# Splitting the last output tile into two column halves that are finished by two engines and stored on two queues

A Trainium2 kernel in raw Bass, reviewed for correctness before it was run.

## The reference

~~~python
import numpy as np
import jax
import jax.numpy as jnp
def _softmax(x, axis=-1):
    return jax.nn.softmax(x, axis=axis)
def _gelu(x):
    return jax.nn.gelu(x, approximate=True)
def _silu(x):
    return jax.nn.silu(x)
def _sigmoid(x):
    return jax.nn.sigmoid(x)
def _layernorm(x, axis=-1, eps=1e-05):
    m = jnp.mean(x, axis=axis, keepdims=True)
    v = jnp.var(x, axis=axis, keepdims=True)
    return (x - m) / jnp.sqrt(v + eps)
def _scatter_add(tgt, idx, src, axis=0):
    return tgt.at[idx].add(src)
def _segment_sum(src, seg, n):
    return jax.ops.segment_sum(src, seg, n)
kernel_name = 'mk_cond_resid_d2_seqx_r2_54c91c'
def setup_inputs(seed: int=0):
    np.random.seed(seed)
    _w = jnp.asarray
    def _rec_inputs():
        import jax
        import jax.numpy as jnp
        _rk = jax.random.key(seed)
        x = -7.109e-05 + 0.9999 * jax.random.normal(jax.random.fold_in(_rk, 1), (8, 1024, 512), jnp.float32)
        _lenS = 1024 - jax.random.randint(jax.random.fold_in(_rk, 7), (8,), 0, max(1, 1024 // 4) + 1, jnp.int32)
        _lenS2 = 1024 - jax.random.randint(jax.random.fold_in(_rk, 8), (8,), 0, max(1, 1024 // 4) + 1, jnp.int32)
        itok_B_0_8 = jax.random.randint(jax.random.fold_in(_rk, 11), (8,), 0, 9, jnp.int32)
        itok_B_0_63 = jax.random.randint(jax.random.fold_in(_rk, 12), (8,), 0, 64, jnp.int32)
        return (x, itok_B_0_8, itok_B_0_63)
    x, itok_B_0_8, itok_B_0_63 = _rec_inputs()
    def _L0_cond_setup():
        import jax, jax.numpy as jnp
        import numpy as np
        LN_EPS = 1e-05
        key = jax.random.key(seed)
        ks = jax.random.split(key, 8)
        B, S, H, A, L = (32, 1024, 512, 128, 10)
        return {'hidden_states': jax.random.normal(ks[0], (B, S, H), dtype=jnp.float32), 'language_ids': jax.random.randint(ks[1], (B,), 0, L, dtype=jnp.int64), 'W1': jax.random.normal(ks[2], (L, H, A), dtype=jnp.float32) * (1.0 / np.sqrt(H)), 'b1': jnp.zeros((L, A), dtype=jnp.float32), 'W2': jax.random.normal(ks[3], (L, A, H), dtype=jnp.float32) * (1.0 / np.sqrt(A)), 'b2': jnp.zeros((L, H), dtype=jnp.float32), 'gamma': jnp.ones((L, H), dtype=jnp.float32), 'beta': jnp.zeros((L, H), dtype=jnp.float32)}
    _L0_cond_all = _L0_cond_setup()
    _L0_cond_in = {k: v for k, v in _L0_cond_all.items() if k in ('W1', 'b1', 'W2', 'b2', 'gamma', 'beta')}
    del _L0_cond_all
    def _L1_cond_setup():
        import jax, jax.numpy as jnp
        import numpy as np
        NUM_CATEGORIES = 64
        INPUT_DIM = 512
        HIDDEN_DIM = 512
        B = 128
        S = 64
        key = jax.random.key(seed)
        kx, kc, kw = jax.random.split(key, 3)
        x = jax.random.normal(kx, (B, S, INPUT_DIM), dtype=jnp.float32)
        cat_ids = jax.random.randint(kc, (B,), 0, NUM_CATEGORIES, dtype=jnp.int32)
        W = 0.02 * jax.random.normal(kw, (NUM_CATEGORIES, INPUT_DIM, HIDDEN_DIM), dtype=jnp.float32)
        b = jnp.zeros((NUM_CATEGORIES, HIDDEN_DIM), dtype=jnp.float32)
        return {'x': x, 'cat_ids': cat_ids, 'W': W, 'b': b}
    _L1_cond_all = _L1_cond_setup()
    _L1_cond_in = {k: v for k, v in _L1_cond_all.items() if k in ('W', 'b')}
    del _L1_cond_all
    return {'x': x, 'itok_B_0_8': itok_B_0_8, 'itok_B_0_63': itok_B_0_63, 'L0_cond_W1': _L0_cond_in['W1'], 'L0_cond_b1': _L0_cond_in['b1'], 'L0_cond_W2': _L0_cond_in['W2'], 'L0_cond_b2': _L0_cond_in['b2'], 'L0_cond_gamma': _L0_cond_in['gamma'], 'L0_cond_beta': _L0_cond_in['beta'], 'L1_cond_W': _L1_cond_in['W'], 'L1_cond_b': _L1_cond_in['b']}
def reference(x, itok_B_0_8, itok_B_0_63, L0_cond_W1, L0_cond_b1, L0_cond_W2, L0_cond_b2, L0_cond_gamma, L0_cond_beta, L1_cond_W, L1_cond_b):
    import jax
    import jax.numpy as jnp
    def _L0_cond_ref(hidden_states, language_ids, W1, b1, W2, b2, gamma, beta):
        import jax, jax.numpy as jnp
        import numpy as np
        LN_EPS = 1e-05
        w1 = W1[language_ids]
        w2 = W2[language_ids]
        h = jnp.einsum('bsh,bha->bsa', hidden_states, w1) + b1[language_ids][:, None, :]
        h = jax.nn.relu(h)
        adapted = jnp.einsum('bsa,bah->bsh', h, w2) + b2[language_ids][:, None, :]
        x = hidden_states + adapted
        mean = jnp.mean(x, axis=-1, keepdims=True)
        var = jnp.mean(jnp.square(x - mean), axis=-1, keepdims=True)
        normed = (x - mean) * jax.lax.rsqrt(var + LN_EPS)
        return normed * gamma[language_ids][:, None, :] + beta[language_ids][:, None, :]
    def _L1_cond_ref(x, cat_ids, W, b):
        import jax, jax.numpy as jnp
        import numpy as np
        NUM_CATEGORIES = 64
        INPUT_DIM = 512
        HIDDEN_DIM = 512
        B = 128
        S = 64
        selected_W = W[cat_ids]
        selected_b = b[cat_ids]
        out = jnp.einsum('bsd,bdh->bsh', x, selected_W) + selected_b[:, None, :]
        return out
    x = x + _L0_cond_ref(x, itok_B_0_8, L0_cond_W1, L0_cond_b1, L0_cond_W2, L0_cond_b2, L0_cond_gamma, L0_cond_beta)
    x = x + _L1_cond_ref(x, itok_B_0_63, L1_cond_W, L1_cond_b)
    return x
_drawn_inputs = setup_inputs
def setup_inputs(seed=0):
    import zlib
    import numpy as np
    out = dict(_drawn_inputs(seed))
    spreads = {'L0_cond_b1': (0.0, 0.1),
     'L0_cond_b2': (0.0, 0.1),
     'L0_cond_gamma': (1.0, 0.2),
     'L0_cond_beta': (0.0, 0.1),
     'L1_cond_b': (0.0, 0.1)}
    factors = {}
    for name, (base, spread) in spreads.items():
        noise = np.random.default_rng([zlib.crc32(name.encode()), seed]).standard_normal(out[name].shape)
        drawn = base * np.exp(spread * noise) if base else spread * noise
        out[name] = jnp.asarray(drawn.astype(out[name].dtype))
    for name, factor in factors.items():
        out[name] = (out[name] * factor).astype(out[name].dtype)
    return out
~~~

## The kernel before

This version passed the check below.

~~~python
from contextlib import ExitStack
import concourse.bass as bass
from concourse import mybir
P = 128
def cond_resid_kernel(nc, x_rows, x_cols, l0_ids, l1_ids, w1_all, w2_all, b2_all, b1_cols,
                      ln_cols, w_all, b_cols, out_cols):
    f32, f32r, i32 = mybir.dt.float32, mybir.dt.float32r, mybir.dt.int32
    ALU = mybir.AluOpType
    ACT = mybir.ActivationFunctionType
    ds = bass.ds
    SAMPLES = l0_ids.shape[1]
    D = x_rows.shape[1]
    A = w1_all.shape[1]
    KC = D // P
    BLOCK = KC
    NB = BLOCK * P
    TILES = x_rows.shape[0] // P
    PER = TILES // SAMPLES
    BLOCKS = TILES // BLOCK
    assert A == P and NB == 512 and D == 512 and PER == 2 * BLOCK
    EPS = 1e-05
    LOAD_COLS, LOAD_ROWS = 10, 6
    XHI, XLO, UP = 7, 6, 5
    BIAS_ROWS = 3
    DOWN = 0
    NORM = -1
    OUT = -7
    FINISH = -8
    LAST = TILES - 1 - FINISH
    PLAIN_UP, PLAIN_DOWN = 2 * PER, PER
    OPEN = 11
    WARM_UPS = 20
    def there(i):
        return 0 <= i < TILES
    def w_part(s):
        m, part = s // PER, s % PER - (3 if s // PER == 0 else 2)
        return m, part if 0 <= m < SAMPLES and -1 <= part < KC else None
    def turned(s):
        first = {1: s - 5, 2: s - 4}.get(s % BLOCK, -1)
        return (first, first + 1) if there(first) else ()
    with ExitStack() as ctx:
        def sb(name, shape, dt=f32):
            return ctx.enter_context(nc.sbuf_tensor(name, shape, dt))
        def ps(name):
            return ctx.enter_context(nc.psum_tensor(name, [P, 512], f32))
        def sem(name):
            return ctx.enter_context(nc.semaphore(name))
        XC, XR, WR, OS = 16, 8, 8, 4
        xT = sb("xT", [P, XC, NB])
        xrow = sb("xrow", [P, XR, D])
        xT_hi = sb("xT_hi", [P, KC, NB], f32r)
        xT_lo = sb("xT_lo", [P, KC, NB], f32r)
        hT = sb("hT", [P, 2, NB])
        hT_hi = sb("hT_hi", [P, 2, NB], f32r)
        hT_lo = sb("hT_lo", [P, 2, NB], f32r)
        y = sb("y", [P, WR, D])
        x1T_hi = sb("x1T_hi", [P, WR, NB], f32r)
        x1T_lo = sb("x1T_lo", [P, WR, NB], f32r)
        out_sb = sb("out_sb", [P, OS, NB])
        w1 = sb("w1", [P, 2, KC, A])
        w2 = sb("w2", [P, 2, D])
        w = sb("w", [P, KC, D])
        w1_hi = sb("w1_hi", [P, 2, KC, A], f32r)
        w1_lo = sb("w1_lo", [P, 2, KC, A], f32r)
        w2_hi = sb("w2_hi", [P, 2, D], f32r)
        w2_lo = sb("w2_lo", [P, 2, D], f32r)
        w_hi = sb("w_hi", [P, 2, KC, D], f32r)
        w_lo = sb("w_lo", [P, 2, KC, D], f32r)
        b2_rows = sb("b2_rows", [P, 2, D])
        b1 = sb("b1", [P, SAMPLES])
        gamma_beta = sb("gamma_beta", [P, SAMPLES, 2 * KC])
        b = sb("b", [P, SAMPLES, KC])
        ident = sb("ident", [P, P])
        ids0 = sb("ids0", [1, SAMPLES], i32)
        ids1 = sb("ids1", [1, SAMPLES], i32)
        eps = sb("eps", [P, 1])
        table = sb("table", [P, 1])
        stats = sb("stats", [P, WR, 6])
        mean_var = sb("mean_var", [P, WR, 2])
        std = sb("std", [P, WR])
        neg_half_var = sb("neg_half_var", [P, WR])
        rstd0 = sb("rstd0", [P, WR])
        newton = sb("newton", [P, WR])
        rstd = sb("rstd", [P, WR])
        shift = sb("shift", [P, WR])
        h_ps = [ps(f"h_ps{k}") for k in range(2)]
        down_ps = [ps(f"down_ps{k}") for k in range(2)]
        turn_ps = [ps(f"turn_ps{k}") for k in range(2)]
        out_ps = [ps(f"out_ps{k}") for k in range(2)]
        first_cols_in = [sem(f"first_cols_in{k}") for k in range(KC)]
        cols_in = [sem(f"cols_in{k}") for k in range(XC // 2)]
        rows_in = [sem(f"rows_in{k}") for k in range(XR // 2)]
        stored = [sem(f"stored{k}") for k in range(OS)]
        ids0_in, ids1_in = sem("ids0_in"), sem("ids1_in")
        w_in = sem("w_in")
        w1_in = [sem(f"w1_in{k}") for k in range(2)]
        w2_in = [sem(f"w2_in{k}") for k in range(2)]
        b2_in = [sem(f"b2_in{k}") for k in range(2)]
        b1_in = [sem(f"b1_in{m}") for m in range(SAMPLES)]
        gamma_beta_in = [sem(f"gamma_beta_in{m}") for m in range(SAMPLES)]
        b_in = [sem(f"b_in{m}") for m in range(SAMPLES)]
        up_done, down_done, turn_done, out_done = (sem(n) for n in ("up_done", "down_done", "turn_done", "out_done"))
        xhi_done, xlo_done = sem("xhi_done"), sem("xlo_done")
        relu_done, hhi_done, hlo_done = sem("relu_done"), sem("hhi_done"), sem("hlo_done")
        rowbias_done, y_done = sem("rowbias_done"), sem("y_done")
        stats_done, mean_var_done, std_done, rstd0_done, newton_done, rstd_done, shift_done, norm_done = (
            sem(n) for n in ("stats_done", "mean_var_done", "std_done", "rstd0_done", "newton_done", "rstd_done",
                             "shift_done", "norm_done"))
        merge_done, x1hi_done, x1lo_done, final_done = (
            sem(n) for n in ("merge_done", "x1hi_done", "x1lo_done", "final_done"))
        w1hi_done, w1lo_done, w2hi_done, w2lo_done, diag_done, whi_done, wlo_done = (
            sem(n) for n in ("w1hi_done", "w1lo_done", "w2hi_done", "w2lo_done", "diag_done", "whi_done", "wlo_done"))
        ident_zero, ident_done, eps_done = (sem(n) for n in ("ident_zero", "ident_done", "eps_done"))
        def wait_cols(engine, i):
            if i < KC:
                engine.wait_ge(first_cols_in[i], 16)
            else:
                pair, slots = i // 2, XC // 2
                before = 0 if pair % slots < KC // 2 else 1
                engine.wait_ge(cols_in[pair % slots], 16 * (pair // slots + before))
        block = ctx.enter_context(nc.Block())
        @block.sync
        def _(sp):
            row0 = {0: sp.value_load(l0_ids[0:1, 0:1], min_val=0, max_val=w1_all.shape[0] // D - 1)}
            row1 = {}
            def l0_row(m, rows):
                if m not in row0:
                    if m == 1:
                        sp.wait_ge(ids0_in, 16)
                    row0[m] = sp.value_load(ids0[0:1, m:m + 1], min_val=0, max_val=w1_all.shape[0] // D - 1)
                return sp.snap(row0[m] * rows)
            def l1_row(m, rows):
                if m not in row1:
                    if m == 0:
                        sp.wait_ge(ids1_in, 16)
                    row1[m] = sp.value_load(ids1[0:1, m:m + 1], min_val=0, max_val=w_all.shape[0] // D - 1)
                return sp.snap(row1[m] * rows)
            def load_w1(m):
                row = l0_row(m, D)
                if 2 <= m < 4:
                    sp.wait_ge(up_done, PER * (m - 1))
                if m >= 4:
                    sp.wait_ge(w1lo_done, m - 3)
                sp.dma_start(w1[:, m % 2], w1_all[ds(row, D), :].rearrange("(k p) a -> p k a", p=P)).then_inc(w1_in[m % 2], 16)
            def load_w2(m):
                row = l0_row(m, A)
                if m == 2:
                    sp.wait_ge(down_done, PER)
                if m >= 3:
                    sp.wait_ge(w2lo_done, m - 2)
                sp.dma_start(w2[:, m % 2], w2_all[ds(row, A), :]).then_inc(w2_in[m % 2], 16)
            def load_w(m):
                row = l1_row(m, D)
                if m >= 1:
                    sp.wait_ge(wlo_done, KC * m)
                sp.dma_start(w[:], w_all[ds(row, D), :].rearrange("(k p) n -> p k n", p=P)).then_inc(w_in, 16)
            def load_b1(m):
                row = l0_row(m, P)
                sp.dma_start(b1[:, m:m + 1], b1_cols[ds(row, P), :]).then_inc(b1_in[m], 16)
            def load_b2(m):
                row = l0_row(m, 1)
                if m >= 2:
                    sp.wait_ge(rowbias_done, PER * (m - 1))
                sp.dma_start(b2_rows[:, m % 2, :], b2_all[ds(row, 1), :].to_broadcast([P, D])
                             ).then_inc(b2_in[m % 2], 16)
            def load_gamma_beta(m):
                row = l0_row(m, P)
                sp.dma_start(gamma_beta[:, m, :], ln_cols[ds(row, P), :]).then_inc(gamma_beta_in[m], 16)
            def load_b(m):
                row = l1_row(m, P)
                sp.dma_start(b[:, m, :], b_cols[ds(row, P), :]).then_inc(b_in[m], 16)
            def load_first_cols(k):
                sp.dma_start(xT[:, k, :], x_cols[k * P:(k + 1) * P, 0:NB]).then_inc(first_cols_in[k], 16)
            def load_cols(i):
                m, half, k = i // PER, (i // BLOCK) % 2, i % KC
                if i >= XC:
                    sp.wait_ge(merge_done, i + 2 - XC)
                sp.dma_start(xT[:, i % XC:i % XC + 2, :],
                             x_cols[m * D + k * P:m * D + (k + 2) * P, half * NB:(half + 1) * NB]
                             .rearrange("(c p) n -> p c n", p=P)).then_inc(cols_in[i // 2 % (XC // 2)], 16)
            def load_rows(i):
                if i >= XR:
                    sp.wait_ge(y_done, i + 2 - XR)
                sp.dma_start(xrow[:, i % XR:i % XR + 2, :],
                             x_rows[i * P:(i + 2) * P, :].rearrange("(t p) d -> p t d", p=P)
                             ).then_inc(rows_in[i // 2 % (XR // 2)], 16)
            def store(i):
                m, half, k = i // PER, (i // BLOCK) % 2, i % KC
                sp.wait_ge(final_done, i + 1)
                sp.dma_start(out_cols[m * D + k * P:m * D + (k + 1) * P, half * NB:(half + 1) * NB],
                             out_sb[:, i % OS, :]).then_inc(stored[i % OS], 16)
            def opening():
                load_w1(0)
                load_first_cols(2)
                load_first_cols(3)
                load_w2(0)
                load_b1(0)
                load_rows(0)
                load_b2(0)
                load_cols(4)
                load_rows(2)
                load_cols(6)
                load_rows(4)
                load_w(0)
                load_gamma_beta(0)
                load_w1(1)
                load_cols(8)
                load_rows(6)
                load_cols(10)
                load_b1(1)
                load_w2(1)
                load_b2(1)
                load_cols(12)
                load_cols(14)
                load_rows(8)
                load_b(0)
                load_gamma_beta(1)
                load_w1(2)
            def step(s):
                if s % 2 == 0 and XC <= s + LOAD_COLS < TILES:
                    load_cols(s + LOAD_COLS)
                if (s + 12) % PER == 0 and 3 <= (s + 12) // PER < SAMPLES:
                    load_w1((s + 12) // PER)
                if (s + 9) % PER == 0 and 2 <= (s + 9) // PER < SAMPLES:
                    load_w2((s + 9) // PER)
                    load_b1((s + 9) // PER)
                if (s + 8) % PER == 0 and 2 <= (s + 8) // PER < SAMPLES:
                    load_b2((s + 8) // PER)
                if (s + 3) % PER == 0 and 2 <= (s + 3) // PER < SAMPLES:
                    load_gamma_beta((s + 3) // PER)
                if s % 2 == 0 and there(s + LOAD_ROWS):
                    load_rows(s + LOAD_ROWS)
                if (s + 1) % PER == 0 and 1 <= (s + 1) // PER < SAMPLES:
                    load_w((s + 1) // PER)
                if s % PER == 2 and PER <= s < TILES:
                    load_b(s // PER)
                if there(s + FINISH):
                    store(s + FINISH)
            opening()
            for s in range(4, LAST + 1):
                step(s)
            for k in range(OS):
                sp.wait_ge(stored[k], 16 * (TILES // OS))
        @block.scalar
        def _(act):
            def x_hi(i):
                wait_cols(act, i)
                if i >= PLAIN_UP + KC:
                    act.wait_ge(up_done, i - KC + 1)
                nc.scalar.copy(xT_hi[:, i % KC, :], xT[:, i % XC, :]).then_inc(xhi_done, 1)
            def w1_high(m):
                act.wait_ge(w1_in[m % 2], 16 * (m // 2 + 1))
                if m >= 4:
                    act.wait_ge(up_done, PER * (m - 1))
                nc.scalar.copy(w1_hi[:, m % 2], w1[:, m % 2]).then_inc(w1hi_done, 1)
            def w2_high(m):
                act.wait_ge(w2_in[m % 2], 16 * (m // 2 + 1))
                if m >= 3:
                    act.wait_ge(down_done, PER * (m - 1))
                nc.scalar.copy(w2_hi[:, m % 2], w2[:, m % 2]).then_inc(w2hi_done, 1)
            def w_high(m, k):
                act.wait_ge(diag_done, m + 1)
                if m >= 2:
                    act.wait_ge(out_done, PER * (m - 1))
                nc.scalar.copy(w_hi[:, m % 2, k], w[:, k]).then_inc(whi_done, 1)
            def relu(blk):
                m = blk // 2
                act.wait_ge(up_done, BLOCK * (blk + 1))
                if blk % 2 == 0:
                    act.wait_ge(b1_in[m], 16)
                if 2 <= blk < 4:
                    act.wait_ge(down_done, BLOCK * (blk - 1))
                if blk >= 4:
                    act.wait_ge(hlo_done, blk - 3)
                nc.scalar.activation(hT[:, blk % 2, :], h_ps[blk % 2][:], ACT.Relu, bias=b1[:, m:m + 1]
                                     ).then_inc(relu_done, 1)
            def h_high(blk):
                act.wait_ge(relu_done, blk + 1)
                if blk >= 4:
                    act.wait_ge(down_done, BLOCK * (blk - 1))
                nc.scalar.copy(hT_hi[:, blk % 2, :], hT[:, blk % 2, :]).then_inc(hhi_done, 1)
            def standard(i):
                r = i % WR
                act.wait_ge(mean_var_done, i + 1)
                nc.scalar.activation(std[:, r:r + 1], mean_var[:, r, 1:2], ACT.Sqrt, bias=eps[:]
                                     ).then_inc(std_done, 1)
            def normalise(i):
                r = slice(i % WR, i % WR + 1)
                act.wait_ge(shift_done, i + 1)
                nc.scalar.activation(y[:, i % WR, :], y[:, i % WR, :], ACT.Identity, bias=shift[:, r],
                                     scale=rstd[:, r]).then_inc(norm_done, 1)
            def x1_high(i):
                beta = KC + i % KC
                act.wait_ge(merge_done, i + 1)
                if i >= WR:
                    act.wait_ge(out_done, BLOCK * (i // BLOCK - 1))
                nc.scalar.activation(x1T_hi[:, i % WR, :], turn_ps[i % 2][:], ACT.Identity,
                                     bias=gamma_beta[:, i // PER, beta:beta + 1]).then_inc(x1hi_done, 1)
            def finish(i):
                act.wait_ge(out_done, i + 1)
                if i % PER == 0:
                    act.wait_ge(b_in[i // PER], 16)
                if i >= OS:
                    act.wait_ge(stored[i % OS], 16 * (i // OS))
                nc.scalar.activation(out_sb[:, i % OS, :], out_ps[i % 2][:], ACT.Identity,
                                     bias=b[:, i // PER, i % KC:i % KC + 1]).then_inc(final_done, 1)
            def opening():
                for k in range(2):
                    nc.scalar.dma_start(xT[:, k, :], x_cols[k * P:(k + 1) * P, 0:NB]).then_inc(first_cols_in[k], 16)
                nc.scalar.dma_start(ids0[:], l0_ids).then_inc(ids0_in, 16)
                nc.scalar.dma_start(ids1[:], l1_ids).then_inc(ids1_in, 16)
                act.wait_ge(eps_done, 1)
                nc.scalar.activation(table[:], eps[:], ACT.Sqrt)
                relu(0)
                standard(0)
                standard(1)
                normalise(0)
                standard(2)
                relu(1)
                normalise(1)
                standard(3)
                w_high(0, 0)
                normalise(2)
                normalise(3)
                w_high(0, 1)
                standard(4)
                w_high(0, 2)
                standard(5)
                w_high(0, 3)
                normalise(4)
                x1_high(0)
                x1_high(1)
                relu(2)
                h_high(2)
                x1_high(2)
                x1_high(3)
                normalise(5)
                standard(6)
                w2_high(1)
                standard(7)
                normalise(6)
                normalise(7)
                finish(0)
                standard(8)
                w1_high(2)
                x_hi(16)
                x1_high(4)
                x1_high(5)
                normalise(8)
                finish(1)
                x_hi(17)
                w_high(1, 0)
                standard(9)
                x1_high(6)
                x1_high(7)
                relu(3)
                h_high(3)
                finish(2)
                normalise(9)
                standard(10)
            def step(s):
                for i in turned(s):
                    x1_high(i)
                if there(s + FINISH):
                    finish(s + FINISH)
                if (s + UP) % BLOCK == BLOCK - 1 and there(s + UP):
                    relu((s + UP) // BLOCK)
                if there(s + XHI):
                    x_hi(s + XHI)
                if (s + UP) % BLOCK == BLOCK - 1 and there(s + UP):
                    h_high((s + UP) // BLOCK)
                if there(s + NORM):
                    normalise(s + NORM)
                m, part = s // PER, s % PER
                if part == 0 and m + 1 < SAMPLES:
                    w1_high(m + 1)
                if part == 4 and m + 1 < SAMPLES:
                    w2_high(m + 1)
                m, k = w_part(s)
                if k is not None and k >= 0:
                    w_high(m, k)
                if there(s + DOWN):
                    standard(s + DOWN)
            opening()
            for s in range(OPEN, LAST + 1):
                step(s)
        @block.vector
        def _(dve):
            nc.vector.memset(eps[:], EPS).then_inc(eps_done, 1)
            def add_rows(i):
                dve.wait_ge(down_done, i + 1)
                dve.wait_ge(rowbias_done, i + 1)
                if i >= WR:
                    dve.wait_ge(turn_done, BLOCK * (i // BLOCK - 1))
                nc.vector.tensor_tensor(y[:, i % WR, :], down_ps[i % 2][:], xrow[:, i % XR, :], ALU.add
                                        ).then_inc(y_done, 1)
            def statistics(i):
                dve.wait_ge(y_done, i + 1)
                nc.vector.bn_stats(stats[:, i % WR, :], y[:, i % WR, :]).then_inc(stats_done, 1)
            def mean_variance(i):
                dve.wait_ge(stats_done, i + 1)
                nc.vector.bn_aggr(mean_var[:, i % WR, :], stats[:, i % WR, :]).then_inc(mean_var_done, 1)
            def rstd_start(i):
                r = slice(i % WR, i % WR + 1)
                dve.wait_ge(std_done, i + 1)
                nc.vector.tensor_scalar(neg_half_var[:, r], mean_var[:, i % WR, 1:2], -0.5, -0.5 * EPS,
                                        ALU.mult, ALU.add)
                nc.vector.reciprocal(rstd0[:, r], std[:, r]).then_inc(rstd0_done, 1)
            def rstd_newton(i):
                r = slice(i % WR, i % WR + 1)
                dve.wait_ge(rstd0_done, i + 1)
                nc.vector.tensor_scalar(newton[:, r], neg_half_var[:, r], rstd0[:, r], rstd0[:, r],
                                        ALU.mult, ALU.mult).then_inc(newton_done, 1)
            def rstd_end(i):
                r = slice(i % WR, i % WR + 1)
                dve.wait_ge(newton_done, i + 1)
                nc.vector.tensor_scalar(rstd[:, r], newton[:, r], 1.5, rstd0[:, r], ALU.add, ALU.mult
                                        ).then_inc(rstd_done, 1)
            def mean_shift(i):
                r = slice(i % WR, i % WR + 1)
                dve.wait_ge(rstd_done, i + 1)
                nc.vector.tensor_scalar(shift[:, r], mean_var[:, i % WR, 0:1], rstd[:, r], -1.0,
                                        ALU.mult, ALU.mult).then_inc(shift_done, 1)
            def merge(i):
                gamma = i % KC
                dve.wait_ge(turn_done, i + 1)
                if i % PER == 0:
                    dve.wait_ge(gamma_beta_in[i // PER], 16)
                nc.vector.scalar_tensor_tensor(turn_ps[i % 2][:], turn_ps[i % 2][:],
                                               gamma_beta[:, i // PER, gamma:gamma + 1],
                                               xT[:, i % XC, :], ALU.mult, ALU.add).then_inc(merge_done, 1)
            def x1_low(i):
                beta = KC + i % KC
                dve.wait_ge(x1hi_done, i + 1)
                nc.vector.scalar_tensor_tensor(x1T_lo[:, i % WR, :], turn_ps[i % 2][:],
                                               gamma_beta[:, i // PER, beta:beta + 1],
                                               x1T_hi[:, i % WR, :].bitcast(f32),
                                               ALU.add, ALU.subtract).then_inc(x1lo_done, 1)
            def opening():
                add_rows(0)
                statistics(0)
                mean_variance(0)
                add_rows(1)
                for i in range(2, 5):
                    rstd_start(i - 2)
                    statistics(i - 1)
                    rstd_newton(i - 2)
                    mean_variance(i - 1)
                    rstd_end(i - 2)
                    add_rows(i)
                    mean_shift(i - 2)
                rstd_start(3)
                rstd_newton(3)
                statistics(4)
                rstd_end(3)
                mean_shift(3)
                mean_variance(4)
                add_rows(5)
                statistics(5)
                rstd_start(4)
                rstd_newton(4)
                mean_variance(5)
                rstd_end(4)
                add_rows(6)
                mean_shift(4)
                rstd_start(5)
                merge(0)
                rstd_newton(5)
                merge(1)
                rstd_end(5)
                x1_low(0)
                x1_low(1)
                mean_shift(5)
                add_rows(7)
                merge(2)
                merge(3)
                x1_low(2)
                x1_low(3)
                statistics(6)
                mean_variance(6)
                statistics(7)
                rstd_start(6)
                rstd_newton(6)
                mean_variance(7)
                rstd_end(6)
                rstd_start(7)
                rstd_newton(7)
                mean_shift(6)
                rstd_end(7)
                mean_shift(7)
                add_rows(8)
                statistics(8)
                mean_variance(8)
                merge(4)
                merge(5)
                rstd_start(8)
                rstd_newton(8)
                x1_low(4)
                rstd_end(8)
                x1_low(5)
                mean_shift(8)
                add_rows(9)
                statistics(9)
                merge(6)
                mean_variance(9)
                merge(7)
                x1_low(6)
                x1_low(7)
                rstd_start(9)
                rstd_newton(9)
                add_rows(10)
                rstd_end(9)
                statistics(10)
                mean_shift(9)
                mean_variance(10)
            def step(s):
                tiles = turned(s)
                if tiles:
                    for i in tiles:
                        merge(i)
                    if there(s + NORM):
                        rstd_start(s + NORM)
                        rstd_newton(s + NORM)
                    if there(s + DOWN):
                        add_rows(s + DOWN)
                    if there(s + NORM):
                        rstd_end(s + NORM)
                    for i in tiles:
                        x1_low(i)
                    if there(s + NORM):
                        mean_shift(s + NORM)
                    if there(s + DOWN):
                        statistics(s + DOWN)
                    if there(s + DOWN):
                        mean_variance(s + DOWN)
                    return
                if there(s + DOWN) and s % BLOCK != 0:
                    add_rows(s + DOWN)
                if there(s + NORM):
                    rstd_start(s + NORM)
                    rstd_newton(s + NORM)
                if there(s + NORM):
                    rstd_end(s + NORM)
                    mean_shift(s + NORM)
                if there(s + DOWN) and s % BLOCK == 0:
                    add_rows(s + DOWN)
                if there(s + DOWN):
                    statistics(s + DOWN)
                    mean_variance(s + DOWN)
            opening()
            for s in range(OPEN, LAST + 1):
                step(s)
        @block.gpsimd
        def _(pool):
            nc.gpsimd.memset(ident[:], 0.0).then_inc(ident_zero, 1)
            pool.wait_ge(ident_zero, 1)
            nc.gpsimd.affine_select(out=ident[:], in_=ident[:], compare_op=ALU.not_equal, fill=1.0, base=0,
                                    pattern=[[-1, P]], channel_multiplier=1).then_inc(ident_done, 1)
            def bias_rows(i):
                m = i // PER
                pool.wait_ge(rows_in[i // 2 % (XR // 2)], 16 * (i // XR + 1))
                if i % PER == 0:
                    pool.wait_ge(b2_in[m % 2], 16 * (m // 2 + 1))
                nc.gpsimd.tensor_tensor(xrow[:, i % XR, :], xrow[:, i % XR, :], b2_rows[:, m % 2, :],
                                        ALU.add).then_inc(rowbias_done, 1)
            def x_lo(i):
                pool.wait_ge(xhi_done, i - PLAIN_UP + 1)
                nc.gpsimd.tensor_tensor(xT_lo[:, i % KC, :], xT[:, i % XC, :],
                                        xT_hi[:, i % KC, :].bitcast(f32), ALU.subtract).then_inc(xlo_done, 1)
            def h_low(blk):
                pool.wait_ge(hhi_done, blk - 1)
                nc.gpsimd.tensor_tensor(hT_lo[:, blk % 2, :], hT[:, blk % 2, :],
                                        hT_hi[:, blk % 2, :].bitcast(f32), ALU.subtract).then_inc(hlo_done, 1)
            def w1_low(m):
                pool.wait_ge(w1hi_done, m - 1)
                nc.gpsimd.tensor_tensor(w1_lo[:, m % 2], w1[:, m % 2], w1_hi[:, m % 2].bitcast(f32),
                                        ALU.subtract).then_inc(w1lo_done, 1)
            def w2_low(m):
                pool.wait_ge(w2hi_done, m)
                nc.gpsimd.tensor_tensor(w2_lo[:, m % 2], w2[:, m % 2], w2_hi[:, m % 2].bitcast(f32),
                                        ALU.subtract).then_inc(w2lo_done, 1)
            def w_diagonal(m):
                pool.wait_ge(w_in, 16 * (m + 1))
                diagonal = w[:].rearrange("p k (j c) -> p (k j) c", c=P)[:, 0:KC * KC:KC + 1, :]
                nc.gpsimd.tensor_tensor(diagonal, diagonal, ident[:].unsqueeze(1).to_broadcast([P, KC, P]),
                                        ALU.add).then_inc(diag_done, 1)
            def w_low(m, k):
                pool.wait_ge(whi_done, KC * m + k + 1)
                nc.gpsimd.tensor_tensor(w_lo[:, m % 2, k], w[:, k], w_hi[:, m % 2, k].bitcast(f32),
                                        ALU.subtract).then_inc(wlo_done, 1)
            def opening():
                for i in range(6):
                    bias_rows(i)
                w_diagonal(0)
                w_low(0, 0)
                bias_rows(6)
                w_low(0, 1)
                bias_rows(7)
                w_low(0, 2)
                w_low(0, 3)
                h_low(2)
                w2_low(1)
                bias_rows(8)
                bias_rows(9)
                w1_low(2)
                x_lo(16)
                bias_rows(10)
                w_diagonal(1)
                w_low(1, 0)
                bias_rows(11)
                h_low(3)
                bias_rows(12)
                x_lo(17)
                bias_rows(13)
            def step(s):
                if OPEN + XLO < s + XLO < TILES:
                    x_lo(s + XLO)
                if there(s + BIAS_ROWS):
                    bias_rows(s + BIAS_ROWS)
                if (s + UP) % BLOCK == BLOCK - 1 and there(s + UP):
                    h_low((s + UP) // BLOCK)
                m, part = s // PER, s % PER
                if part == 0 and m + 1 < SAMPLES:
                    w1_low(m + 1)
                if part == 4 and m + 1 < SAMPLES:
                    w2_low(m + 1)
                m, k = w_part(s)
                if k == -1:
                    w_diagonal(m)
                elif k is not None:
                    w_low(m, k)
            pool.wait_ge(ident_done, 1)
            opening()
            for s in range(OPEN, TILES):
                step(s)
        @block.tensor
        def _(pe):
            def product(out, terms, first=True, last=True):
                for n, (lhsT, rhs) in enumerate(terms):
                    mm = nc.tensor.matmul(out, lhsT, rhs, start=first and n == 0,
                                          stop=last and n == len(terms) - 1)
                return mm
            def up(i):
                k, blk, m = i % KC, i // BLOCK, i // PER
                if i < PLAIN_UP:
                    wait_cols(pe, i)
                    if i % PER == 0:
                        pe.wait_ge(w1_in[m], 16)
                else:
                    pe.wait_ge(xlo_done, i - PLAIN_UP + 1)
                    if i % PER == 0:
                        pe.wait_ge(w1lo_done, m - 1)
                if k == 0 and blk >= 2:
                    pe.wait_ge(relu_done, blk - 1)
                if i < PLAIN_UP:
                    terms = [(w1[:, m, k], xT[:, i % XC, :])]
                else:
                    hi, lo = w1_hi[:, m % 2, k], w1_lo[:, m % 2, k]
                    terms = [(hi, xT_hi[:, k]), (lo, xT_hi[:, k]), (hi, xT_lo[:, k])]
                product(h_ps[blk % 2][:], terms, first=k == 0, last=k == KC - 1).then_inc(up_done, 1)
            def down(i):
                blk, m = i // BLOCK, i // PER
                rows = slice((i % BLOCK) * P, (i % BLOCK + 1) * P)
                if i < PLAIN_DOWN:
                    if i % BLOCK == 0:
                        pe.wait_ge(relu_done, blk + 1)
                    if i == 0:
                        pe.wait_ge(w2_in[0], 16)
                else:
                    if i % BLOCK == 0:
                        pe.wait_ge(hlo_done, blk - 1)
                    if i % PER == 0:
                        pe.wait_ge(w2lo_done, m)
                if i >= 2:
                    pe.wait_ge(y_done, i - 1)
                if i < PLAIN_DOWN:
                    terms = [(hT[:, blk % 2, rows], w2[:, 0, :])]
                else:
                    hi, lo = hT_hi[:, blk % 2, rows], hT_lo[:, blk % 2, rows]
                    terms = [(hi, w2_hi[:, m % 2]), (hi, w2_lo[:, m % 2]), (lo, w2_hi[:, m % 2])]
                product(down_ps[i % 2][:], terms).then_inc(down_done, 1)
            def turn(i):
                k, blk = i % KC, i // BLOCK
                if k == 0:
                    pe.wait_ge(norm_done, BLOCK * (blk + 1))
                if i >= 2 and i % 2 == 0:
                    pe.wait_ge(x1lo_done, i)
                for t in range(BLOCK):
                    mm = nc.tensor.transpose(turn_ps[i % 2][:, t * P:(t + 1) * P],
                                             y[:, (blk * BLOCK + t) % WR, k * P:(k + 1) * P], ident[:])
                mm.then_inc(turn_done, 1)
            def out(i):
                j, blk, m = i % KC, i // BLOCK, i // PER
                if i % PER == 0:
                    pe.wait_ge(wlo_done, KC * (m + 1))
                if j == 0:
                    pe.wait_ge(x1lo_done, BLOCK * (blk + 1))
                if i >= 2:
                    pe.wait_ge(final_done, i - 1)
                cols = slice(j * P, (j + 1) * P)
                terms = []
                for k in range(KC):
                    hi, lo = w_hi[:, m % 2, k, cols], w_lo[:, m % 2, k, cols]
                    x1 = (blk * BLOCK + k) % WR
                    terms += [(hi, x1T_hi[:, x1]), (lo, x1T_hi[:, x1]), (hi, x1T_lo[:, x1])]
                product(out_ps[i % 2][:], terms).then_inc(out_done, 1)
            def opening():
                for i in range(BLOCK):
                    up(i)
                down(0)
                down(1)
                up(4)
                up(5)
                down(2)
                down(3)
                up(6)
                up(7)
                down(4)
                down(5)
                up(8)
                down(6)
                up(9)
                turn(0)
                turn(1)
                up(10)
                up(11)
                down(7)
                turn(2)
                turn(3)
                up(12)
                out(0)
                up(13)
                down(8)
                out(1)
                turn(4)
                turn(5)
                up(14)
                down(9)
                out(2)
                turn(6)
                turn(7)
                up(15)
                out(3)
                down(10)
            def step(s):
                for i in turned(s):
                    turn(i)
                if there(s + DOWN):
                    down(s + DOWN)
                if there(s + UP):
                    up(s + UP)
                if there(s + OUT):
                    out(s + OUT)
            pe.wait_ge(ident_done, 1)
            for _ in range(WARM_UPS):
                nc.tensor.matmul(turn_ps[0][:, :P], ident[:], ident[:], start=True, stop=True)
            opening()
            for s in range(OPEN, TILES - OUT):
                step(s)
def kernel(x, itok_B_0_8, itok_B_0_63, L0_cond_W1, L0_cond_b1, L0_cond_W2, L0_cond_b2, L0_cond_gamma,
           L0_cond_beta, L1_cond_W, L1_cond_b):
    import numpy as np
    import concourse.bacc as bacc
    from concourse.bass_utils import run_bass_kernel_spmd
    x, W1, W2, W = (np.asarray(a) for a in (x, L0_cond_W1, L0_cond_W2, L1_cond_W))
    S, R, D = x.shape
    def columns(a):
        a = np.asarray(a)
        return a.reshape(a.shape[0], -1, P).transpose(0, 2, 1).reshape(a.shape[0] * P, -1)
    arrays = {
        "x_rows": x.reshape(S * R, D),
        "x_cols": x.transpose(0, 2, 1).reshape(S * D, R),
        "l0_ids": np.asarray(itok_B_0_8).reshape(1, S),
        "l1_ids": np.asarray(itok_B_0_63).reshape(1, S),
        "w1_all": W1.reshape(-1, W1.shape[-1]),
        "w2_all": W2.reshape(-1, D),
        "b2_all": np.asarray(L0_cond_b2),
        "b1_cols": columns(L0_cond_b1),
        "ln_cols": np.concatenate([columns(L0_cond_gamma), columns(L0_cond_beta)], axis=1),
        "w_all": W.reshape(-1, D),
        "b_cols": columns(L1_cond_b),
    }
    arrays = {n: np.ascontiguousarray(a) for n, a in arrays.items()}
    nc = bacc.Bacc("TRN2", target_bir_lowering=False, num_devices=1)
    args = [nc.dram_tensor(n, a.shape, mybir.dt.from_np(a.dtype), kind="ExternalInput").ap()
            for n, a in arrays.items()]
    out = nc.dram_tensor("out_cols", (S * D, R), mybir.dt.float32, kind="ExternalOutput").ap()
    cond_resid_kernel(nc, *args, out)
    r = run_bass_kernel_spmd(nc, [arrays], core_ids=[0])
    got = r.results[0]["out_cols"]
    return np.ascontiguousarray(got.reshape(S, D, R).transpose(0, 2, 1))
~~~

## The change

The change shortens the tail of the kernel. The final output tile is computed as two 256-column products in different PSUM banks, so the first half can be evacuated and stored while the second half is still on the tensor engine. ScalarE and the sync queue handle the first half as before. VectorE adds the bias to the second half, and the scalar queue stores it, with new semaphores `last_done` and `last_stored` for that path.

~~~diff
--- before.py
+++ after.py
@@ -105,10 +105,10 @@
         rowbias_done, y_done = sem("rowbias_done"), sem("y_done")
         stats_done, mean_var_done, std_done, rstd0_done, newton_done, rstd_done, shift_done, norm_done = (
             sem(n) for n in ("stats_done", "mean_var_done", "std_done", "rstd0_done", "newton_done", "rstd_done",
                              "shift_done", "norm_done"))
-        merge_done, x1hi_done, x1lo_done, final_done = (
-            sem(n) for n in ("merge_done", "x1hi_done", "x1lo_done", "final_done"))
+        merge_done, x1hi_done, x1lo_done, final_done, last_done, last_stored = (
+            sem(n) for n in ("merge_done", "x1hi_done", "x1lo_done", "final_done", "last_done", "last_stored"))
         w1hi_done, w1lo_done, w2hi_done, w2lo_done, diag_done, whi_done, wlo_done = (
             sem(n) for n in ("w1hi_done", "w1lo_done", "w2hi_done", "w2lo_done", "diag_done", "whi_done", "wlo_done"))
         ident_zero, ident_done, eps_done = (sem(n) for n in ("ident_zero", "ident_done", "eps_done"))
         def wait_cols(engine, i):
@@ -185,11 +185,12 @@
                              x_rows[i * P:(i + 2) * P, :].rearrange("(t p) d -> p t d", p=P)
                              ).then_inc(rows_in[i // 2 % (XR // 2)], 16)
             def store(i):
                 m, half, k = i // PER, (i // BLOCK) % 2, i % KC
+                n = NB if i < TILES - 1 else NB // 2
                 sp.wait_ge(final_done, i + 1)
-                sp.dma_start(out_cols[m * D + k * P:m * D + (k + 1) * P, half * NB:(half + 1) * NB],
-                             out_sb[:, i % OS, :]).then_inc(stored[i % OS], 16)
+                sp.dma_start(out_cols[m * D + k * P:m * D + (k + 1) * P, half * NB:half * NB + n],
+                             out_sb[:, i % OS, 0:n]).then_inc(stored[i % OS], 16)
             def opening():
                 load_w1(0)
                 load_first_cols(2)
                 load_first_cols(3)
@@ -240,8 +241,9 @@
             for s in range(4, LAST + 1):
                 step(s)
             for k in range(OS):
                 sp.wait_ge(stored[k], 16 * (TILES // OS))
+            sp.wait_ge(last_stored, 16)
         @block.scalar
         def _(act):
             def x_hi(i):
                 wait_cols(act, i)
@@ -301,10 +303,15 @@
                 if i % PER == 0:
                     act.wait_ge(b_in[i // PER], 16)
                 if i >= OS:
                     act.wait_ge(stored[i % OS], 16 * (i // OS))
-                nc.scalar.activation(out_sb[:, i % OS, :], out_ps[i % 2][:], ACT.Identity,
+                n = NB if i < TILES - 1 else NB // 2
+                nc.scalar.activation(out_sb[:, i % OS, 0:n], out_ps[i % 2][:, 0:n], ACT.Identity,
                                      bias=b[:, i // PER, i % KC:i % KC + 1]).then_inc(final_done, 1)
+            def store_last_half():
+                act.wait_ge(last_done, 1)
+                nc.scalar.dma_start(out_cols[(SAMPLES - 1) * D + (KC - 1) * P:SAMPLES * D, 2 * NB - NB // 2:2 * NB],
+                                    out_sb[:, OS - 1, NB // 2:]).then_inc(last_stored, 16)
             def opening():
                 for k in range(2):
                     nc.scalar.dma_start(xT[:, k, :], x_cols[k * P:(k + 1) * P, 0:NB]).then_inc(first_cols_in[k], 16)
                 nc.scalar.dma_start(ids0[:], l0_ids).then_inc(ids0_in, 16)
@@ -383,8 +390,9 @@
                     standard(s + DOWN)
             opening()
             for s in range(OPEN, LAST + 1):
                 step(s)
+            store_last_half()
         @block.vector
         def _(dve):
             nc.vector.memset(eps[:], EPS).then_inc(eps_done, 1)
             def add_rows(i):
@@ -435,8 +443,13 @@
                 nc.vector.scalar_tensor_tensor(x1T_lo[:, i % WR, :], turn_ps[i % 2][:],
                                                gamma_beta[:, i // PER, beta:beta + 1],
                                                x1T_hi[:, i % WR, :].bitcast(f32),
                                                ALU.add, ALU.subtract).then_inc(x1lo_done, 1)
+            def finish_last_half():
+                dve.wait_ge(out_done, TILES + 1)
+                nc.vector.tensor_scalar(out_sb[:, OS - 1, NB // 2:], out_ps[TILES % 2][:, 0:NB // 2],
+                                        b[:, SAMPLES - 1, KC - 1:KC], 1.0, ALU.add, ALU.mult
+                                        ).then_inc(last_done, 1)
             def opening():
                 add_rows(0)
                 statistics(0)
                 mean_variance(0)
@@ -549,8 +562,9 @@
                     mean_variance(s + DOWN)
             opening()
             for s in range(OPEN, LAST + 1):
                 step(s)
+            finish_last_half()
         @block.gpsimd
         def _(pool):
             nc.gpsimd.memset(ident[:], 0.0).then_inc(ident_zero, 1)
             pool.wait_ge(ident_zero, 1)
@@ -702,9 +716,15 @@
                 for k in range(KC):
                     hi, lo = w_hi[:, m % 2, k, cols], w_lo[:, m % 2, k, cols]
                     x1 = (blk * BLOCK + k) % WR
                     terms += [(hi, x1T_hi[:, x1]), (lo, x1T_hi[:, x1]), (hi, x1T_lo[:, x1])]
-                product(out_ps[i % 2][:], terms).then_inc(out_done, 1)
+                if i < TILES - 1:
+                    product(out_ps[i % 2][:], terms).then_inc(out_done, 1)
+                    return
+                n = NB // 2
+                product(out_ps[i % 2][:, 0:n], [(lhsT, x1[:, 0:n]) for lhsT, x1 in terms]).then_inc(out_done, 1)
+                pe.wait_ge(final_done, TILES - 1)
+                product(out_ps[TILES % 2][:, 0:n], [(lhsT, x1[:, n:]) for lhsT, x1 in terms]).then_inc(out_done, 1)
             def opening():
                 for i in range(BLOCK):
                     up(i)
                 down(0)
~~~

## The check

The check is the build for the chip, then a run in the instruction-level simulator with its race detector on. The run must end, and the outputs must be finite and agree with the reference within bounds. The ways it can end:

A. it passes
B. a data race: two accesses to the same memory (SBUF, PSUM or DRAM) that nothing orders, a PSUM bank conflict among them
C. a semaphore race: a wait that different increments can meet, or an increment or clear that is not ordered with a wait and can change what the wait sees
D. deadlock or hang: instructions wait on each other for ever, whether the build finds the cycle, the simulator stops, or the run times out
E. NaN or inf turns up in an output or on the way
F. wrong values: finite, but they differ from the reference by more than the check allows
G. a read of memory that was never written or still holds another tile's data, or an access out of bounds
H. the build refuses the kernel: no space, an operand or instruction that the hardware rules do not allow, or a check of the builder such as low-precision accumulation
I. the chip stops the program with an error

## The review, before the run

The sizes are TILES = 64, PER = 8, OS = 4, NB = 512 and LAST = 71. Only tile 63 changes.

**Semaphore counts.** `out_done` reaches 64 after the first half and 65 after the second. `finish(63)` waits for 64 and `dve.wait_ge(out_done, TILES + 1)` waits for 65. All increments come from PE in order. `final_done` still ends at 64. `stored[3]` still receives sixteen increments of 16, and `last_stored` receives one. These are safe.

**Progress.** The second half needs `final_done` at 63, which is `finish(62)`. That needs only `out_done` at 63 and `stored[2]` at 240. ACT issues `store_last_half` after `finish(63)`, and DVE does not depend on it. There is no cycle.

**PSUM.** The first half goes to `out_ps[1]` after `final_done >= 62`, so `finish(61)` has left that bank. The second half goes to `out_ps[0]` after `final_done >= 63`, so `finish(62)` has left it. ACT then reads bank 1 while PE writes bank 0 and DVE later reads bank 0. There is no bank conflict. Each half starts its own accumulation group in its own bank and finishes all twelve terms there.

**Indices.** Tile 63 is sample 7, half 1, chunk 3. The sync store writes columns 512:768 and the scalar store writes 768:1024 of rows 3968:4096. Bias column `b[:, 7, 3:4]` is right. The list comprehension's `x1` shadows an integer only inside its own scope.

**Bias visibility.** DVE never waits on `b_in[7]`. ACT waited on it in `finish(56)`, PE waits for `finish(62)`, and DVE waits for PE, so this read is ordered transitively.

**Numerics and operands.** `(psum + b) * 1.0` matches the Identity activation with a bias. One PSUM tensor input with an SBUF pointer scalar is allowed.

**SBUF slot reuse, the doubtful place.** Slot 3 of `out_sb` last held tile 59. `store(59)` reads all of `out_sb[:, 3, :]`, columns 256:512 included, and signals `stored[3]`, bringing it to 15 × 16 = 240. ACT protects its own write in `finish(63)` with `act.wait_ge(stored[i % OS], 16 * (i // OS))`, which is exactly 240.

The DVE write to `out_sb[:, OS - 1, NB // 2:]` has only the `out_done` wait in front of it. Tracing back, `out_done` = 65 needs PE past `pe.wait_ge(final_done, TILES - 1)`, hence `finish(62)`. The ACT stream up to that point has waited for these stores:
- `finish(59)` waited for `stored[3] >= 224`, which is `store(55)`.
- `finish(60)` and `finish(61)` waited for `store(56)` and `store(57)`.
- `finish(62)` waited for `stored[2] >= 240`, which is `store(58)`.

None of them waits for `store(59)`. The first wait that does is in `finish(63)`, whose increment brings `final_done` to 64, and neither PE nor DVE waits for 64.

Queue order does not rescue it. The sync queue issues `store(59)` at s = 67, after all loads, and no later transfer on that queue is waited for before the DVE write. The Trainium skill's page "DMA: Bandwidth & Descriptors" also says that only the full completion count shows a DMA has finished.

So the DVE write and the DMA read of `store(59)` overlap in bytes with nothing ordering them. About four tiles of matmuls separate them in time, so values would probably come out right. A detector that follows happens-before edges should still report the pair. `dve.wait_ge(stored[OS - 1], 16 * (TILES // OS - 1))` before the `tensor_scalar` would close it.

The place that deserves the least trust is `finish_last_half`, for its missing wait on `stored[OS - 1]`.

Chances: A 9%, B 84%, C 2%, D 1%, E 0.5%, F 1%, G 0.5%, H 1.5%, I 0.5%.

Forecast: B

## The result

The version failed with a data race.

~~~text
RaceCondition: Single-core race (core 0)
WRITE(out_sb) without proper synchronization with prior op READ(out_sb) that updates stored3 to 240, but this WRITE only waited on stored3 >= 224. The prior op is SDMA packets on HWDGE queue of SP (qSPDynamicHW) engines 0,1,2,3,4,5,6,7,8,9,10,11,12,13,14,15 (#179 on engine 0).
Prior Instruction I-772 :  SP DMACopy wait:S[final_done]>=60 out=[dt.float32@out_cols_set+4063232:[[1024, 128], [1, 512]]] in=[dt.float32@out_sb_set+1536:[[2048, 128], [1, 512]]] queue=qSPDynamicHW mode=Copy oob_is_err=True cce_op=AluOpType.bypass single_packet=False ant_dge_precooked=True  update:S[stored3]+=16
Current Instruction I-3137 : DVE TensorScalarPtr wait:S[out_done]>=65 out=[dt.float32@out_sb_set+1792:[[2048, 128], [1, 256]]] in=[dt.float32@out_ps0_set:[[512, 128], [1, 256]], dt.float32@b_set+31:[[32, 128], [1, 1]], 1] op0=AluOpType.add reverse0=False op1=AluOpType.mult reverse1=False apply_transpose=False is_tensor_scalar_addr=False is_scalar_tensor_tensor=False is_tensor_tensor_scan=False negate_second_output=False  update:S[last_done]++1
~~~

## The repair

A later version passed the same check. Against the failing version:

~~~diff
--- before.py
+++ after.py
@@ -446,6 +446,7 @@
                                                ALU.add, ALU.subtract).then_inc(x1lo_done, 1)
             def finish_last_half():
                 dve.wait_ge(out_done, TILES + 1)
+                dve.wait_ge(stored[OS - 1], 16 * (TILES // OS - 1))
                 nc.vector.tensor_scalar(out_sb[:, OS - 1, NB // 2:], out_ps[TILES % 2][:, 0:NB // 2],
                                         b[:, SAMPLES - 1, KC - 1:KC], 1.0, ALU.add, ALU.mult
                                         ).then_inc(last_done, 1)
~~~

## Why

**The fault.** `finish_last_half` writes `out_sb[:, OS - 1, NB // 2:]` on VectorE after a single wait, `dve.wait_ge(out_done, TILES + 1)`. That wait orders the write after the matmuls. It does not order it after the earlier store that reads the same slot.

With OS = 4, slot 3 holds tiles 3, 7, ..., 55, 59, 63. Its last user before tile 63 is tile 59. `store(59)` waits for `final_done` at 60 and reads the whole slot, because `n = NB` for every tile but the last. The message shows exactly this:

- The prior op waits on `S[final_done]>=60` and reads from `out_sb_set+1536`, which is 3 × 512, with 512 elements per partition.
- Its destination offset 4063232 is 3968 × 1024. That is row 7 × 512 + 3 × 128 at column 0, the place of tile 59.
- The current op writes from `out_sb_set+1792`, which is 1536 + 256, with 256 elements. This is the second half of what `store(59)` reads.

**Where 224 comes from.** `store(59)` is the fifteenth increment on `stored[3]`, so it brings the semaphore to 240. VectorE has no wait of its own on `stored[3]`, so the most that it knows of that semaphore comes through PE; its direct waits on ACT's increments reach back to earlier points.

The matmuls that bring `out_done` to 65 follow `pe.wait_ge(final_done, TILES - 1)`, which is 63, the increment of `finish(62)`. In ACT's order before that point the last wait on `stored[3]` is in `finish(59)`: 16 × (59 // 4) = 224. `finish(60)`, `finish(61)` and `finish(62)` wait on `stored[0]`, `stored[1]` and `stored[2]`. The wait for 240 is in `finish(63)`, whose increment makes `final_done` 64, and neither PE nor VectorE waits for 64.

Before the change, `finish(63)` wrote the whole slot behind its own wait. The change moved half of the write to another engine and left the wait behind.

**The repair.** The one added line is `dve.wait_ge(stored[OS - 1], 16 * (TILES // OS - 1))`, which is 16 × 15 = 240 on `stored[3]`. VectorE now waits until `store(59)` has given its full increment.

The value cannot be reached early. The only later increment on `stored[3]` is `store(63)`, which waits for `final_done` at 64, and `finish(63)` has itself waited for 240 before giving that. So 240 means fifteen finished stores. The wait adds no cycle, since `store(59)` depends on nothing that VectorE does at its end.

This cures the fault; it does not merely silence the check, because it makes the write follow the read it could have overtaken. The repair has no other line.

The repaired version passed with the rest of the split as it was: the two PSUM banks, the count of 65 on `out_done`, the bias read with no VectorE wait on `b_in`, and the second store queue.

**Not settled.** The simulator stopped on the ordering. No run shows whether the bytes stored for tile 59 would have come out wrong.

## On a chip

It could do harm on a chip: if `store(59)` were still reading when VectorE wrote, columns 256:512 of its output rows could receive values of tile 63, and nothing in the kernel would report it. This rests on the code and on the Trainium skill's "DMA: Bandwidth & Descriptors", by which only the full completion count shows that a transfer is done. At least the matmuls of tiles 61, 62 and 63 lie between `finish(59)` and the write, so it may seldom happen, and no run on a chip is shown.

## The review in hindsight

The review named the fault, the pair of accesses and the letter. The deciding step was to list the `stored` waits of `finish(59)` to `finish(62)` in ACT's stream and find that "None of them waits for `store(59)`". Its 224 for `finish(59)` and 240 for `store(59)` are the two numbers in the message, and the wait it proposed is the repair's line.

One estimate is loose: "About four tiles of matmuls separate them in time". The code guarantees only three between `finish(59)` and the write, and none between the read itself and the write. `pe.wait_ge(final_done, i - 1)` puts the products of tile 61 after `finish(59)`, but tile 60 waits only for `final_done` at 59 and may run before `finish(59)` ends. The forecast did not rest on that figure.

## What to carry to other kernels

When part of a write to a reused buffer moves to another engine, carry over every wait that guarded the old write and that the new engine's own waits do not already cover, directly or through a chain, the one on the slot's previous reader included. Then find what the new engine knows through the semaphores it does wait on, and compare that value with the count the previous reader's completion gives. A wait in one engine's stream covers another engine only if a later increment from that stream is itself waited for, directly or through a chain of other engines or transfers.
